# A change to a kernel

A Trainium2 kernel in raw Bass. Each change is traced through the code before it is run; then its result is given, and at the end why.

## The inputs

From the reference program:

~~~python
kernel_name = 'mk_macaron_d1_jaxref_r4_7463c1'
~~~

The reference program's inputs, by name, type and shape:

~~~text
L0_attn_x: float32 [4, 1024, 256]
L0_attn_Wq: float32 [256, 256]
L0_attn_bq: float32 [256]
L0_attn_Wk: float32 [256, 256]
L0_attn_bk: float32 [256]
L0_attn_Wv: float32 [256, 256]
L0_attn_bv: float32 [256]
L0_attn_Wo: float32 [256, 256]
L0_attn_bo: float32 [256]
L0_attn_J_attn: float32 [16, 16, 16]
L0_attn_lambda_attn: float32 []
L0_ffn_Wg: float32 [256, 8]
L0_ffn_W_in: float32 [8, 256, 1024]
L0_ffn_W_out: float32 [8, 512, 256]
~~~

## The kernel

This version passes the check below. Parts that the changes do not touch are left out, as marked.

~~~python
from contextlib import ExitStack
import concourse.bass as bass
from concourse import mybir
F32 = mybir.dt.float32
F32R = mybir.dt.float32r
BF16 = mybir.dt.bfloat16
I32 = mybir.dt.int32
ALU = mybir.AluOpType
ACT = mybir.ActivationFunctionType
AX = mybir.AxisListType
P = 128
BATCH, SEQ, D = 4, 1024, 256
TOK = BATCH * SEQ
NT = TOK // P
KD = D // P
EXP, TOPK, FF = 8, 2, 512
CAP = 1280
ST = CAP // P
KF = FF // P
NK = TOPK * NT
SLOTS = EXP * ST
ROW = 264
LN_EPS = 1e-5
CHUNKS = [(0, 512), (512, 512), (1024, 256)]
class Kit:
# ... lines 26 to 33 left out
    def part(self, eng):
        eng.sem_inc(self.step_sem("parted"), 1)
# ... lines 36 to 39 left out
    def sems_again(self, prefix, names):
        if prefix not in self.kept:
            self.kept[prefix] = self.sems(prefix, names)
        return self.kept[prefix]
    def clear_again(self, eng):
        for sems in self.kept.values():
            for sem in sems:
                eng.sem_clear(sem)
# ... lines 48 to 51 left out
def chain(kit, eng, sem):
    def link(ins):
        kit.steps[sem] = kit.steps.get(sem, 0) + 1
        ins.then_inc(kit.step_sem(sem), 1)
        eng.wait_ge(kit.step_sem(sem), kit.steps[sem])
    return link
def loop_chain(kit, eng, sem, i, steps):
    start = kit.steps.get(sem, 0)
    def link(ins):
        link.done += 1
        ins.then_inc(kit.step_sem(sem), 1)
        eng.wait_ge(kit.step_sem(sem), i * steps + (start + link.done))
# ... lines 64 to 67 left out
    kit.steps[sem] = kit.steps.get(sem, 0) + trips * steps
# ... lines 69 to 132 left out
def rstd_of(nc, link, mean, rstd, stats, tmp, root_ready, act_ready, done=1):
# ... lines 134 to 141 left out
    nc.vector.scalar_tensor_tensor(ve, a, 0.25, b, ALU.mult, ALU.add).then_inc(root_ready, 1)
# ... lines 143 to 148 left out
NIN, NOUT = KD * 2 * FF, KF * D
W_PARTS = [(z * NIN // 2, (z + 1) * NIN // 2) for z in range(2)] + [(NIN, NIN + NOUT)]
def expert_weights(kit, ctx, r):
    sb = lambda n, dt=F32: kit.sb(f"e{r}_{n}", [P, NIN + NOUT], dt, ctx)
    whole = lambda n: kit.sb(f"e{r}_{n}", [P, SLOTS], I32, ctx)
    return {"raw": sb("w_raw"), "hi": [sb(f"w_hi{u}", F32R) for u in range(2)], "lo": [sb(f"w_lo{u}", F32R) for u in range(2)],
            "token": whole("token"), "sum_row": whole("sum_row"),
            "choice": [kit.sb(f"e{r}_choice{k}", [P, SLOTS], F32, ctx) for k in range(TOPK)],
            "slots": [kit.sb(f"e{r}_slots{u}", [P, ST * ROW], F32, ctx) for u in range(2)],
            "slots_in": [kit.sems(f"e{r}_slots_in{u}", "0 1 2") for u in range(2)]}
def chunk_of(j):
    return [ci for ci, (c0, n) in enumerate(CHUNKS) if c0 <= j * P < c0 + n][0]
def gather_slots(pool, held, xn_dram, e, j):
    at = e * ST + j
    pool.indirect_dma_start(held["slots"][e % 2][:, j * ROW:(j + 1) * ROW], None, xn_dram,
                            bass.IndirectOffsetOnAxis(ap=held["token"][:, at:at + 1], axis=0)).then_inc(held["slots_in"][e % 2][chunk_of(j)], 16)
FIRST_TILES = CHUNKS[0][1] // P
def load_weights(eng, weights, w_in_dram, w_out_dram, e, sem):
    eng.dma_start(weights["raw"][:, 0:NIN].rearrange("p (k f) -> p k f", k=KD),
                  w_in_dram.rearrange("e (k p) f -> p (e k) f", p=P)[:, bass.ds(e * KD, KD), :]).then_inc(sem, 16)
    eng.dma_start(weights["raw"][:, NIN:].rearrange("p (k d) -> p k d", k=KF),
                  w_out_dram.rearrange("e (k p) d -> p (e k) d", p=P)[:, bass.ds(e * KF, KF), :]).then_inc(sem, 16)
def route(kit, c, r, x_dram, wg_dram, w_in_dram, w_out_dram, xn_dram, sum_dram, held):
    nc, x, wg = kit.nc, c["x"], c["wg"]
    CH, G = 2, NT // 4
# ... lines 174 to 179 stand in the diff
        ps = lambda n, s: kit.ps(f"r{r}_{n}", s, ctx)
        mean, rstd = sb("mean", [P, NT]), sb("rstd", [P, NT])
        tmp = [sb(f"tmp{i}", [P, NT]) for i in range(3)]
        xn = sb("xn", [P, NT * D])
        gates = sb("gates", [P, NT, ROW - D])
        xnT = [sb(f"xnT{u}", [P, KD, 4 * P]) for u in range(2)]
        lgT = [sb(f"lgT{u}", [EXP, 4 * P]) for u in range(2)]
        prob, pick = sb("prob", [P, U, EXP]), sb("pick", [P, U, EXP])
        hot, spot = (sb(n, [P, TOPK, NT, EXP]) for n in ("hot", "spot"))
        hot_bf = sb("hot_bf", [P, TOPK, NT, EXP], BF16)
        earlier = sb("earlier", [NK, NK, EXP], BF16)
        best, rk, slot, keep, column, within = (sb(n, [P, TOPK, NT]) for n in ("best", "rk", "slot", "keep", "column", "within"))
        slot_i, tile_i, within_i, number_i = (sb(n, [P, NK], I32) for n in ("slot_i", "tile_i", "within_i", "number_i"))
        number = sb("number", [P, NK])
        den, sums = sb("den", [P, U]), sb("sums", [P, NT])
        is_within = [sb(f"is_within{u}", [P, N, P], BF16) for u in range(2)]
        is_column = [sb(f"is_column{u}", [P, N, SLOTS], BF16) for u in range(2)]
        valued = [sb(f"valued{u}", [P, N, 2 * SLOTS], BF16) for u in range(2)]
        row, none = sb("row", [P, SLOTS]), sb("none", [P, SLOTS])
# ... lines 199 to 201 left out
        rank_ps, list_ps = tp[0][:, 0, :], ps("list", [P, 512])
        lg = [a[:, 0:U * EXP].rearrange("p (t e) -> p t e", e=EXP) for a in lg_ps]
# ... lines 204 to 212 stand in the diff
                if r == 0:
                    load_x(kit, c, nc.sync, x_dram)
                load_weights(nc.sync, held, w_in_dram, w_out_dram, 0, w_loaded)
                for q in range(NT // 4):
                    sp.wait_ge(normed, (q + 1) * 4)
                    sp.dma_start(xn_dram.rearrange("(t p) d -> p t d", p=P)[:, q * 4:(q + 1) * 4, 0:D],
                                 xn[:, q * 4 * D:(q + 1) * 4 * D].rearrange("p (t d) -> p t d", d=D)).then_inc(rows_out, 16)
                if r == 0:
                    clear_aside(c, nc.sync, sum_dram)
                sp.dma_start(sum_dram[0:TOK, :].rearrange("(t p) d -> p t d", p=P), x[:].rearrange("p (t d) -> p t d", d=D)).then_inc(sums_out, 16)
                sp.wait_ge(gates_ready, TOPK)
                sp.dma_start(xn_dram.rearrange("(t p) d -> p t d", p=P)[:, :, D:], gates[:]).then_inc(gates_out, 16)
                sp.wait_ge(c["zeroed"], 2 * 16)
                sp.wait_ge(sums_out, 16)
            @block.gpsimd
            def _(pool):
                link = chain(kit, pool, "pool_step")
                if r == 0:
                    build_constants(kit, c, pool, link)
# ... lines 232 to 237 stand in the diff
                for j in range(FIRST_TILES):
                    gather_slots(nc.gpsimd, held, xn_dram, 0, j)
            @block.vector
            def _(dve):
                link = chain(kit, dve, "dve_step")
                def normalize(tiles, part):
                    rstd_of(nc, link, mean[:, tiles], rstd[:, tiles], c["stats"][:, tiles, :], [a[:, tiles] for a in tmp],
                            root_ready, root_done, part + 1)
                    for t in range(NT)[tiles]:
                        nc.vector.tensor_scalar(xn[:, t * D:(t + 1) * D], x[:, t * D:(t + 1) * D], mean[:, t:t + 1],
                                                rstd[:, t:t + 1], ALU.subtract, ALU.mult).then_inc(normed, 1)
                for part, tiles in enumerate(HALVES):
# ... lines 250 to 257 left out
                def choose(i):
                    tiles = slice(i * U, (i + 1) * U)
                    wide = lambda a: a.unsqueeze(2).to_broadcast([P, U, EXP])
                    dve.wait_ge(logits_done, (i + 1) * G // CH)
                    link(nc.vector.reduce_max(den[:], lg[i], AX.X))
                    nc.vector.tensor_tensor(prob[:], lg[i], wide(den[:]), ALU.subtract).then_inc(centred, 1)
# ... lines 264 to 266 left out
                    link(nc.vector.tensor_tensor(prob[:], prob[:], wide(den[:]), ALU.mult))
                    rank = c["rank"][:].unsqueeze(1).to_broadcast([P, U, EXP])
                    for k in range(TOPK):
                        link(nc.vector.reduce_max(best[:, k, tiles], prob[:], AX.X))
                        link(nc.vector.tensor_tensor(pick[:], prob[:], wide(best[:, k, tiles]), ALU.is_ge))
                        link(nc.vector.tensor_tensor(pick[:], pick[:], rank, ALU.mult))
                        link(nc.vector.reduce_max(rk[:, k, tiles], pick[:], AX.X))
                        link(nc.vector.tensor_tensor(hot[:, k, tiles, :], rank, wide(rk[:, k, tiles]), ALU.is_equal))
                        if k == 0:
# ... lines 276 to 284 stand in the diff
                nc.vector.tensor_tensor(earlier[:], c["before_tile"][:].unsqueeze(2).to_broadcast([NK, NK, EXP]),
                                        per_tile.unsqueeze(1).to_broadcast([NK, NK, EXP]), ALU.mult).then_inc(tiles_added, 1)
                dve.wait_ge(ranked, 1)
                ranks = rank_ps.rearrange("p (k t e) -> p k t e", k=TOPK, e=EXP)
                link(nc.vector.tensor_tensor(spot[:], ranks, hot[:], ALU.mult))
# ... lines 290 to 295 left out
                link(nc.vector.scalar_tensor_tensor(column[:], rk[:], -float(ST), column[:], ALU.mult, ALU.add))
                link(nc.vector.tensor_scalar(keep[:], slot[:], float(CAP), None, ALU.is_lt))
                link(nc.vector.tensor_scalar(column[:], column[:], float(EXP * ST + SLOTS), None, ALU.add))
                link(nc.vector.tensor_tensor(column[:], column[:], keep[:], ALU.mult))
                link(nc.vector.tensor_scalar(column[:], column[:], -float(SLOTS), None, ALU.add))
                dve.wait_ge(numbered, 1)
                for z in range(PIECES):
# ... lines 303 to 316 stand in the diff
                        link(nc.vector.tensor_scalar(sums[:], sums[:], 1e-9, None, ALU.max))
                        link(nc.vector.reciprocal(sums[:], sums[:]))
                        link(nc.vector.tensor_scalar(sums[:], sums[:], 0.5, None, ALU.mult))
                        dve.wait_ge(gates_clear, 1)
                        for k in range(TOPK):
                            nc.vector.tensor_tensor(gates[:, :, k], best[:, k, :], sums[:], ALU.mult).then_inc(gates_ready, 1)
                dve.wait_ge(listed, 1)
                lane, tile = listed_ps[:, 0:SLOTS], listed_ps[:, SLOTS:]
                first, second = (a[:] for a in held["choice"])
                link(nc.vector.tensor_scalar(second, tile, float(NT + 1), None, ALU.is_ge))
                link(nc.vector.tensor_scalar(row[:], tile, float(P), -float(P), ALU.mult, ALU.add))
                link(nc.vector.tensor_tensor(row[:], row[:], lane, ALU.add))
                link(nc.vector.scalar_tensor_tensor(row[:], second, -float(TOK), row[:], ALU.mult, ALU.add))
                nc.vector.tensor_scalar(held["token"][:], row[:], 0.0, None, ALU.max).then_inc(list_ready, 1)
                link(nc.vector.tensor_scalar(none[:], tile, 0.0, None, ALU.is_equal))
                link(nc.vector.tensor_tensor(none[:], none[:], c["aside"][:], ALU.mult))
                link(nc.vector.tensor_tensor(held["sum_row"][:], row[:], none[:], ALU.add))
                link(nc.vector.tensor_scalar(first, second, -1.0, 1.0, ALU.mult, ALU.add))
            @block.scalar
            def _(act):
                if r == 0:
                    nc.scalar.dma_start(c["wg"][:], wg_dram.rearrange("(k p) e -> p k e", p=P)).then_inc(c["wg_in"], 16)
                def roots(part):
                    tiles = HALVES[part]
                    act.wait_ge(root_ready, part + 1)
                    nc.scalar.activation(rstd[:, tiles], tmp[2][:, tiles], ACT.Sqrt).then_inc(root_done, 1)
# ... lines 343 to 347 left out
                def taken(g):
# ... lines 349 to 351 left out
                    nc.scalar.copy(lgT[g % 2][:], lgT_ps[0:EXP, :]).then_inc(lgT_ready, 1)
# ... lines 353 to 355 left out
                def weights_high(z):
                    a, b = W_PARTS[z]
                    if z == 0:
                        act.wait_ge(w_loaded, 32)
                    nc.scalar.copy(held["hi"][0][:, a:b], held["raw"][:, a:b]).then_inc(w_split, 1)
# ... lines 361 to 375 left out
                for z in range(PIECES):
                    act.wait_ge(is_made, z + 1)
                    if z >= 2:
                        act.wait_ge(piece_read, z - 1)
                    nc.scalar.activation(valued[z % 2][:, :, 0:SLOTS], is_column[z % 2][:], ACT.Copy, scale=c["lane"][:, 0:1]).then_inc(lane_made, 1)
            @block.tensor
            def _(pe):
                pe.wait_ge(c["made"], 1)
                pe.wait_ge(c["wg_in"], 16)
                def transposes(g):
                    if g >= 2:
                        pe.wait_ge(xnT_ready, g - 1)
                    for v in range(4):
                        t = g * 4 + v
                        pe.wait_ge(normed, t + 1)
                        for k in range(KD):
                            last = nc.tensor.transpose(tp[g % 2][:, k, v * P:(v + 1) * P], xn[:, t * D + k * P:t * D + (k + 1) * P], c["ident"][:])
                    last.then_inc(tposed, 1)
# ... lines 394 to 400 left out
                def turn_back(g):
                    pe.wait_ge(lgT_ready, g + 1)
                    for v in range(4):
                        last = nc.tensor.transpose(lg[g // (G // CH)][:, (g * 4 + v) % U, :], lgT[g % 2][:, v * P:(v + 1) * P], c["ident"][0:EXP, 0:EXP])
# ... lines 405 to 416 left out
                for e in range(EXP):
# ... lines 418 to 420 left out
                pe.wait_ge(tiles_added, 1)
                nc.tensor.matmul(rank_ps, c["ones_bf"][0:NK, :], earlier[:].rearrange("p a e -> p (a e)"),
                                 start=False, stop=True).then_inc(ranked, 1)
# ... lines 424 to 430 stand in the diff
                        last.then_inc(piece_read, 1)
                pe.wait_ge(piece_read, PIECES)
                pe.sem_inc(listed, 1)
def experts(kit, c, r, w_in_dram, w_out_dram, xn_dram, sum_dram, held, out_dram):
    nc = kit.nc
    with ExitStack() as ctx:
        sb = lambda n, s, dt=F32: kit.sb(f"e{r}_{n}", s, dt, ctx)
        ps = lambda n, s: kit.ps(f"e{r}_{n}", s, ctx)
        w_raw, w_hi, w_lo = held["raw"], held["hi"], held["lo"]
        slots, slots_in, sum_row = held["slots"], held["slots_in"], held["sum_row"]
# ... lines 441 to 452 left out
        (w_loaded, w_split, w_rest, s_tposed, s_hi_done, s_lo_done, a_done, g_done, gelu_done, hid_done,
         h_hi_done, h_lo_done, o_done, res_ready, res_free, gate_parts, gate_ready, copied) = kit.sems_again(
            "experts", "w_loaded w_split w_rest s_tposed s_hi_done s_lo_done a_done g_done gelu_done hid_done "
            "h_hi_done h_lo_done o_done res_ready res_free gate_parts gate_ready copied")
        added = kit.sem(f"e{r}_added")
        NC, NW = len(CHUNKS), len(W_PARTS)
        w_in_at = lambda w, k, f: w[:, k * 2 * FF + f * P:k * 2 * FF + (f + 1) * P]
        w_out_at = lambda w, k: w[:, NIN + k * D:NIN + (k + 1) * D]
# ... lines 461 to 467 stand in the diff
            body(EXP // 2 - 1, 1, False)
        with nc.Block() as block:
            @block.sync
            def _(sp):
                sp.sem_inc(w_rest, NW)
                for e in range(1, EXP):
                    sp.wait_ge(w_rest, e * NW)
                    load_weights(nc.sync, held, w_in_dram, w_out_dram, e, w_loaded)
                if out_dram is not None:
                    sp.wait_ge(added, EXP * ST * 16)
# ... lines 478 to 480 left out
            def _(pool):
# ... lines 482 to 490 left out
                for j in range(FIRST_TILES, ST):
                    gather_slots(nc.gpsimd, held, xn_dram, 0, j)
                for e in range(EXP):
                    if e + 1 < EXP:
                        if e:
                            pool.wait_ge(s_tposed, e * NC)
                        for j in range(ST):
                            gather_slots(nc.gpsimd, held, xn_dram, e + 1, j)
# ... lines 499 to 501 left out
                    for ci in range(NC):
                        send(e, ci)
                pool.wait_ge(added, EXP * ST * 16)
            @block.vector
            def _(dve):
                dve.sem_inc(o_done, O0)
                def slots_lo(e, ci):
                    c0, n = CHUNKS[ci]
# ... lines 510 to 518 stand in the diff
                        dve.wait_ge(o_done, e * ST + c0 // P + O0)
                        for f in range(KF):
                            m = e * NC * KF + ci * KF + f
                            q = m_(u, ci, f) % 2
                            dve.wait_ge(gelu_done, m + 1)
                            dve.wait_ge(g_done, m + 1)
                            dve.wait_ge(h_lo_done, m + 1)
                            nc.vector.tensor_tensor(hid[q][:, 0:n], act_a[q][:, 0:n], g_ps[q][:, 0:n],
                                                    ALU.mult).then_inc(hid_done, 1)
                            dve.wait_ge(hid_done, m + 1 + HID0)
                            nc.vector.tensor_copy(h_hi[h][:, f, 0:n], hid[q][:, 0:n]).then_inc(h_hi_done, 1)
# ... lines 530 to 538 stand in the diff
                        dve.wait_ge(gate_parts, (e + 1) * TOPK)
                        dve.wait_ge(res_ready, (e + 1) * ST)
                        nc.vector.tensor_tensor(gate[u][:], by_choice[0][:], by_choice[1][:], ALU.add).then_inc(gate_ready, 1)
                    def weights_rest(z):
                        a, b = W_PARTS[z]
# ... lines 544 to 555 stand in the diff
                    hidden(2)
                    if more:
# ... lines 558 to 564 stand in the diff
                act.sem_inc(hid_done, HID0)
                act.sem_inc(h_lo_done, HID0)
                def slots_hi(e, ci):
# ... lines 568 to 576 stand in the diff
                            q = m_(u, ci, f) % 2
# ... lines 578 to 583 stand in the diff
                            act.wait_ge(res_free, e + 1)
                            act.wait_ge(gate_ready, e + 1)
# ... lines 586 to 589 left out
                    def weights_high(z):
                        a, b = W_PARTS[z]
                        if z == 0:
# ... lines 593 to 600 stand in the diff
                    if more:
                        weights_high(1)
                    results(0)
                    if more:
                        weights_high(2)
                    gelu(2)
                    if more:
                        slots_hi(e + 1, 0)
                    results(1)
                    if more:
# ... lines 611 to 617 stand in the diff
                pe.sem_inc(s_lo_done, 1)
                pe.sem_inc(res_ready, RES0)
                def transposes(e, u, tile, ci):
                    c0, n = CHUNKS[ci]
                    pe.wait_ge(slots_in[u][ci], (tile + 1) * 16 * (n // P))
                    pe.wait_ge(s_lo_done, e * NC + ci + 1)
                    for j in range(n // P):
                        for k in range(KD):
# ... lines 626 to 636 stand in the diff
                            m = e * NC * KF + ci * KF + f
                            q = m_(u, ci, f) % 2
                            pe.wait_ge(hid_done, m + 1)
                            for half, bank, done in ((0, a_ps, a_done), (KF, g_ps, g_done)):
                                terms = [(w, s, k) for k in range(KD)
                                         for w, s in ((w_hi[u], s_hi), (w_hi[u], s_lo), (w_lo[u], s_hi))]
                                for z, (w, s, k) in enumerate(terms):
                                    last = nc.tensor.matmul(bank[q][:, 0:n], w_in_at(w, k, half + f),
# ... lines 645 to 650 stand in the diff
                        pe.wait_ge(h_lo_done, e * NC * KF + (ci + 1) * KF + HID0)
                        for j in range(n // P):
# ... lines 653 to 656 left out
                            for z, (w, s, k) in enumerate(terms):
                                last = nc.tensor.matmul(o_ps[(u * ST + c0 // P + j) % 2][:, 0:D],
                                                        s[:, k, j * P:(j + 1) * P], w_out_at(w, k),
# ... lines 660 to 667 stand in the diff
                    if more:
                        transposes(e + 1, 1 - u, next_tile, 0)
                    down(1)
                    if more:
# ... lines 672 to 678 stand in the diff
    sb = lambda n, s, dt=F32: kit.sb(f"q_{n}", s, dt, ctx)
    proj = {"w": w, "raw": sb("w_raw", [P, PROJ_W + KD * P]), "loads": 3 + 2 * KD + 2 + 1,
            "hi": sb("w_hi", [P, PROJ_W + KD * P], F32R), "lo": sb("w_lo", [P, PROJ_W + KD * P], F32R),
            "bias": sb("bias", [P, 3, KD]),
            "bv": sb("bv", [P, D]), "lam": sb("lam", [P, 1])}
    proj["in"], proj["split"] = kit.sems("q", "w_in w_split")
    proj["x_in"] = kit.sems("q_x_in", "0 1 2 3")
    return proj
def load_projections(eng, proj):
    w, loaded = proj["w"], proj["in"]
    for m, name in enumerate(("WqT", "WkT", "WvT")):
        eng.dma_start(proj["raw"][:, m * KD * D:(m + 1) * KD * D].rearrange("p (k e) -> p k e", k=KD),
                      w[name].rearrange("(k p) e -> p k e", p=P)).then_inc(loaded, 16)
    for m, name in enumerate(("bq", "bk")):
        for k in range(KD):
            eng.dma_start(proj["bias"][:, m, k:k + 1], w[name][k * P:(k + 1) * P].rearrange("(p o) -> p o", o=1)).then_inc(loaded, 16)
    eng.dma_start(proj["bv"][:], w["bv"].partition_broadcast(P)).then_inc(loaded, 16)
    eng.dma_start(proj["lam"][:], w["lam"].partition_broadcast(P)).then_inc(loaded, 16)
    eng.dma_start(proj["raw"][:, PROJ_W:].rearrange("p (g e) -> p g e", g=KD),
                  w["J"].rearrange("g p e -> p g e")).then_inc(loaded, 16)
def load_group(eng, group, packs, v_dram, gi, sem):
    qp, kp, vg = group
    rows = packs.rearrange("n a (r j) c -> n (a r) (j c)", j=GH)[bass.ds(gi, 1), :, :]
    for t, to, at, n in ((qp, 0, 0, 4 * HD), (qp, 4 * HD, 0, 2 * HD), (kp, 0, 4 * HD, 2 * HD), (kp, 2 * HD, 4 * HD, 4 * HD)):
# ... lines 703 to 710 left out
def project(kit, c, proj, sum_dram, packs, v_dram, group, group_in):
    nc, x = kit.nc, c["x"]
    U = QC // P
    with ExitStack() as ctx:
# ... lines 715 to 738 left out
        def in_turn(eng, body):
            body(0, True)
            with eng.Fori(1, BATCH - 1) as b:
# ... lines 742 to 747 stand in the diff
                rows = lambda a: a.rearrange("p (t d) -> p t d", d=D)
                def reload(b):
# ... lines 750 to 753 left out
                for b in range(1, BATCH):
# ... lines 755 to 757 left out
                def body(b):
                    for half in range(2):
                        i = b * 2 + half
                        for g in range(KD):
                            def send(arrays, out):
                                for z in range(2):
                                    to = packs.rearrange("(b g) a p c -> b g p a c", g=NG)[bass.ds(b, 1), 2 * g + z, :, arrays, half * QC:(half + 1) * QC]
                                    sp.dma_start(to.rearrange("o p a c -> (o p) a c"),
                                                 pack[g][z * HALF:(z + 1) * HALF, arrays, :].bitcast(F32)).then_inc(out[g], 16)
                            sp.wait_ge(pool_lo, 6 + (i + 1) * 6 - (3 if g == 0 else 0))
                            kit.part(sp)
                            send(slice(K_HI, 8), k_out)
                            sp.wait_ge(lo_done, 2 + (i + 1) * 2 - (1 if g == 0 else 0))
                            kit.part(sp)
                            send(slice(0, K_HI), q_out)
                        sp.wait_ge(v_read, (i + 1) * U + 2)
                        for g in range(NG):
                            sp.dma_start(v_dram.rearrange("(b g) t p c -> b g t p c", g=NG)
                                         [bass.ds(b, 1), g, half * U:(half + 1) * U, :, :].rearrange("o t p c -> p (o t) c"),
                                         vals[:, :, g * GH:(g + 1) * GH, :].rearrange("p u h c -> p u (h c)")).then_inc(v_out, 16)
                with nc.sync.Fori(0, BATCH // 2) as b:
                    body(b)
                for out in q_out + k_out:
                    sp.wait_ge(out, OUTS + BATCH // 2 * 2 * OUTS)
                sp.wait_ge(v_out, 16 + BATCH // 2 * 2 * NG * 16)
# ... lines 783 to 785 left out
                for out in q_out + k_out:
                    sp.wait_ge(out, OUTS + 2 * BATCH * OUTS)
                sp.wait_ge(v_out, 16 + 2 * BATCH * NG * 16)
            @block.gpsimd
            def _(pool):
# ... lines 791 to 793 left out
                with nc.gpsimd.Fori(0, 2 * BATCH) as i:
                    for g in range(KD):
                        for n, (name, hi, lo) in enumerate((("q", Q_HI, Q_LO), ("k", K_HI, K_LO), ("tk", TK_HI, TK_LO))):
                            pool.wait_ge(hi_done, i * 10 + g * 5 + (1, 3, 4)[n])
                            nc.gpsimd.tensor_tensor(pack[g][:, lo, :], full[name][g][:], pack[g][:, hi, :].bitcast(F32),
                                                    ALU.subtract).then_inc(pool_lo, 1)
            @block.vector
            def _(dve):
                link = chain(kit, dve, "dve_step")
                def statistics(b0, b1, done):
                    for b in range(b0, b1):
                        dve.wait_ge(proj["x_in"][b], 16)
                        for t in range(b * BT, (b + 1) * BT):
                            tile_stats(nc, c, t).then_inc(stats_done, 1)
                    dve.wait_ge(stats_done, b1 * BT)
                    ts = slice(b0 * BT, b1 * BT)
                    rstd_of(nc, link, mean[:, ts], rstd[:, ts], c["stats"][:, ts, :], [a[:, ts] for a in tmp], root_ready, root_done, done)
                dve.sem_inc(tposed, 1)
                def norm(i):
                    dve.wait_ge(tposed, i + 1)
                    for u in range(U):
                        t = i * U + u
                        nc.vector.tensor_scalar(stage[u][:], x[:, bass.ds(t * D, D)],
                                                mean[:, bass.ds(t, 1)], rstd[:, bass.ds(t, 1)],
                                                ALU.subtract, ALU.mult).then_inc(normed, 1)
                def x_rest(i, half):
                    dve.wait_ge(x_hi_done, i + 1)
                    nc.vector.tensor_tensor(x_lo[half][:], tp[:], x_hi[half][:].bitcast(F32), ALU.subtract).then_inc(x_lo_done, 1)
                def splits(i, g):
                    for n, (name, to) in enumerate((("q", pack[g][:, Q_HI, :]), ("tq", tq_hi[g][:]),
# ... lines 824 to 829 left out
                        if name == "tq":
                            dve.wait_ge(hi_done, i * 10 + g * 5 + 2)
                            nc.vector.tensor_tensor(tq_lo[g][:], full["tq"][g][:], tq_hi[g][:].bitcast(F32),
                                                    ALU.subtract).then_inc(tq_rest, 1)
                def tangents(i, g):
                    dve.wait_ge(t_done, i * 2 + g + 1)
                    dve.wait_ge(lo_done, i * 2 + 2)
                    nc.vector.tensor_scalar(full["t"][g][:], t_ps[g][:], lam[:, 0:1], None, ALU.mult).then_inc(t_read, 1)
# ... lines 838 to 840 left out
                    nc.vector.tensor_tensor(pack[g][:, T_LO, :], full["t"][g][:], pack[g][:, T_HI, :].bitcast(F32),
                                            ALU.subtract).then_inc(lo_done, 1)
                def body(b, more):
                    for half in range(2):
                        i = b * 2 + half
                        go_on = more or half == 0
                        if go_on:
                            norm(i + 1)
                        splits(i, 0)
                        tangents(i, 0)
                        if go_on:
                            x_rest(i + 1, 1 - half)
                        splits(i, 1)
                        tangents(i, 1)
                        dve.wait_ge(v_out, 16 + i * NG * 16)
                        for u in range(U):
# ... lines 857 to 864 stand in the diff
                nc.vector.tensor_tensor(proj["lo"][:], proj["raw"][:], proj["hi"][:].bitcast(F32), ALU.subtract).then_inc(proj["split"], 1)
                nc.vector.tensor_scalar(proj["bias"][:, 2, :], proj["bias"][:, 0, :], 0.25, None, ALU.mult).then_inc(proj["split"], 1)
                x_rest(0, 0)
                dve.wait_ge(v_ready, 2)
                in_turn(nc.vector, body)
            @block.scalar
            def _(act):
                def roots(b0, b1, done):
                    act.wait_ge(root_ready, done)
                    ts = slice(b0 * BT, b1 * BT)
                    nc.scalar.activation(rstd[:, ts], tmp[2][:, ts], ACT.Sqrt).then_inc(root_done, 1)
# ... lines 876 to 878 left out
                def body(b, more):
                    for half in range(2):
                        i = b * 2 + half
                        for g in range(KD):
                            if g == 1 and (more or half == 0):
                                x_high(i + 1, 1 - half)
                            for m in range(2):
                                n = g * 2 + m
                                names = (("q", "tq"), ("k", "tk"))[m]
                                act.wait_ge(y_done, i * 4 + n + 1)
                                act.wait_ge(pool_lo, i * 6 + 6)
                                act.wait_ge(tq_rest, i * 2 + 2)
                                if m == 0:
                                    nc.scalar.activation(full["q"][g][:], y_ps[n % 2][:], ACT.Identity, bias=bias[:, 2, g:g + 1],
                                                         scale=0.25).then_inc(full_done, 1)
                                else:
                                    nc.scalar.activation(full["k"][g][:], y_ps[n % 2][:], ACT.Identity,
# ... lines 896 to 903 stand in the diff
                x_high(0, 0)
                in_turn(nc.scalar, body)
            @block.tensor
            def _(pe):
# ... lines 908 to 910 left out
                def split_product(out, terms, last_sem):
                    for z, (a, b) in enumerate(terms):
                        last = nc.tensor.matmul(out, a, b, start=(z == 0), stop=(z == len(terms) - 1))
                    last.then_inc(last_sem, 1)
                def transposes(i):
                    pe.wait_ge(x_lo_done, i + 1)
                    for u in range(U):
                        pe.wait_ge(normed, i * U + u + 1)
                        for k in range(KD):
                            last = nc.tensor.transpose(tp[:, k, u * P:(u + 1) * P], stage[u][:, k * P:(k + 1) * P], c["ident"][:])
                    last.then_inc(tposed, 1)
# ... lines 922 to 938 left out
                def body(b, more):
                    for half in range(2):
                        i = b * 2 + half
                        go_on = more or half == 0
                        first_products(i, half)
                        if go_on:
                            transposes(i + 1)
                        q_or_k(i, half, 1, 0)
                        tangents(i, 0)
                        q_or_k(i, half, 1, 1)
                        tangents(i, 1)
                        for u in range(U):
                            values(i, half, u)
# ... lines 952 to 960 left out
def attend(kit, c, packs, v_dram, o_dram, inv_dram, bo_dram, group, group_in):
# ... lines 962 to 974 left out
    with ExitStack() as ctx:
# ... lines 976 to 1001 left out
        SHARE = [2] * (NS * GH)
        Q, PER_GROUP, LEAD, LAG = NS * GH, GH * NU, NU, 4
# ... lines 1004 to 1012 left out
        def events(g, q):
            first = PER_GROUP * (g + 1) + LEAD + sum(SHARE[:q])
# ... lines 1015 to 1023 left out
        with nc.Block() as block:
# ... lines 1025 to 1045 left out
            def _(pool):
# ... lines 1047 to 1055 left out
                nc.gpsimd.tensor_tensor(xv, xv, bo[:].unsqueeze(1).to_broadcast([P, NT, D]), ALU.add).then_inc(bo_added, 1)
                def body(g, u):
                    for s in range(NS):
                        for z, (kt, col, q0, w, lead) in enumerate(on_diagonal(s)):
                            if z == 0:
                                pool.wait_ge(weighed, 2 + g * NS * GH + (s + 1) * GH)
                                kit.part(pool)
                            block_w = wts[(u * NS + s) % 2][:, :, col:col + P]
                            nc.gpsimd.affine_select(out=block_w, in_=block_w, compare_op=ALU.is_ge, fill=0.0, base=0,
                                                    pattern=[[0, GH], [1, P]], channel_multiplier=-1).then_inc(cleared, 1)
# ... lines 1066 to 1093 left out
            def _(act):
# ... lines 1095 to 1113 left out
                def body(g, u):
                    for s in range(NS):
                        for j in range(GH):
                            q = s * GH + j
                            act.wait_ge(scored, g * NS * GH + q + 1)
                            if j == 0:
                                act.wait_ge(mixed, g * NS + s + 1)
                            w = WIDTH[s]
                            nc.scalar.activation(wts[(u * NS + s) % 2][:, j, 0:w], s_ps[q % 2][:, 0:w], ACT.Exp).then_inc(weighed, 1)
                            if s == 2 and j == 3:
                                take(g, 0)
                            if s == 3 and j == 0:
                                store(g, 0)
                            for n, h, z in (events(g, q - 1) if q else events(g - 1, Q - 1) if g else []):
                                if z is None:
                                    row(n, h)
                            for n, h, z in events(g, q):
                                if z is None:
                                    negate(n, h)
                    take(g, 1)
                    store(g, 1)
# ... lines 1135 to 1140 left out
            def _(pe):
# ... lines 1142 to 1195 left out
                def body(g, u):
                    for s in range(NS):
                        for j in range(GH):
                            q = s * GH + j
                            to_come = events(g, q)
                            ahead(to_come[:1])
                            score(g, u, s, j)
                            ahead(to_come[1:2])
                            if s:
                                blocks = STEPS[s - 1][1]
                                when = {1: (3,), 2: (1, 3), 3: (2, 3)}[len(blocks)]
                                part = {j_: blocks[n:n + 1] if n + 1 < len(when) else blocks[n:] for n, j_ in enumerate(when)}.get(j)
                                if part:
                                    mix(g, u, s - 1, part, j == 3)
                            ahead(to_come[2:])
                    mix(g, u, NS - 1, STEPS[NS - 1][1], True)
# ... lines 1212 to 1214 left out
def project_out(kit, c, o_dram, inv_dram, wo_dram):
    nc, x = kit.nc, c["x"]
    U = QC // P
    with ExitStack() as ctx:
# ... lines 1219 to 1228 left out
        with nc.Block() as block:
            @block.sync
            def _(sp):
# ... lines 1232 to 1236 left out
                def load(b, half):
                    sp.wait_ge(averaged, b * 2 + half + 1)
                    for k in range(KD):
                        heads = bass.ds(b * HEADS + k * HK, HK)
                        sp.dma_start(o[half][:, k, :], of_heads(o_dram)[heads, 0:HD, half, :]).then_inc(o_in[half], 16)
                        sp.dma_start(inv[half][:, k, :], inv_of[heads, half:half + 1, :]
                                     .to_broadcast([HK, HD, QC])).then_inc(o_in[half], 16)
# ... lines 1244 to 1271 left out
            def _(pool):
                pool.sem_inc(y_done, 2 * U)
                with nc.gpsimd.Fori(0, BATCH) as b:
                    for half in range(2):
# ... lines 1276 to 1278 left out
                        nc.gpsimd.tensor_tensor(mean[half][:], o[half][:], inv[half][:], ALU.mult).then_inc(averaged, 1)
# ... lines 1280 to 1294 left out
def program(nc, x, w, out):
    with ExitStack() as ctx:
        kit = Kit(nc, ctx)
# ... lines 1298 to 1305 left out
        def mixture(r, out_dram):
            with ExitStack() as both:
                held = expert_weights(kit, both, r)
# ... lines 1309 to 1350 left out
~~~

## The check

Each version is built for the chip and then run in the instruction-level simulator with its race detector on. The run must end, and the outputs must be finite and agree with the reference within bounds. A version can fail by a data race, a semaphore race, a deadlock, NaN or inf, wrong values, a read of memory that it has not written, or a refusal by the build. The simulator fills memory that was never written with NaN and refuses most reads of bytes that still belong to an earlier tile. The race detector takes semaphore waits and drains, with what follows from them, as order. Queue order serves between TensorE's matmuls and transposes, except in the row-tile case below; on another engine it does not order a compute instruction's write after an earlier compute instruction's read, whatever the distance. It also counts as data races, when nothing orders them, two engines on one PSUM bank and 32-partition quadrant, reads included; two matmuls from different row tiles of one tiling mode into one bank and quadrant; and two Pool instructions in which different Q7 cores both read or both write the same 16 partitions, the cores being counted from each operand's start partition. A wait on an engine's compute instruction covers its earlier compute instructions. Most reads of SBUF or PSUM bytes last written under another tensor's name are refused, padding included.

## Change 1, to the kernel above

~~~diff
--- before.py
+++ after.py
@@ -174,6 +174,7 @@
     U = NT // CH
     PIECES = 4
     N = NK // PIECES
+    BY_POOL = 3
     HALVES = [slice(0, U), slice(U, NT)] if r == 0 else [slice(0, NT)]
     with ExitStack() as ctx:
         sb = lambda n, s, dt=F32: kit.sb(f"r{r}_{n}", s, dt, ctx)
@@ -204,9 +205,9 @@
         listed_ps, per_tile = list_ps[:, 0:2 * SLOTS], list_ps[0:NK, 2 * SLOTS:2 * SLOTS + EXP]
         stats_done = kit.sem(f"r{r}_stats_done")
         (root_ready, root_done, normed, tposed, xnT_ready, lgT_done, lgT_ready, logits_done, centred, powered, hot_ready, tiles_counted,
-         tiles_added, ranked, numbered, is_made, lane_made, within_made, column_made, piece_read, listed, list_ready, rows_out, gates_clear, gates_ready, gates_out, sums_out, w_loaded, w_split, w_rest) = kit.sems_again(
+         tiles_added, ranked, numbered, is_made, lane_made, within_made, column_made, numbers_made, piece_read, listed, list_ready, rows_out, gates_clear, gates_ready, gates_out, sums_out, w_loaded, w_split, w_rest) = kit.sems_again(
             "route", "root_ready root_done normed tposed xnT_ready lgT_done lgT_ready logits_done centred powered hot_ready tiles_counted "
-            "tiles_added ranked numbered is_made lane_made within_made column_made piece_read listed list_ready rows_out gates_clear gates_ready gates_out sums_out w_loaded w_split w_rest")
+            "tiles_added ranked numbered is_made lane_made within_made column_made numbers_made piece_read listed list_ready rows_out gates_clear gates_ready gates_out sums_out w_loaded w_split w_rest")
         with nc.Block() as block:
             @block.sync
             def _(sp):
@@ -232,6 +233,17 @@
                 nc.gpsimd.memset(gates[:], 0.0).then_inc(gates_clear, 1)
                 link(nc.gpsimd.iota(number_i[:], pattern=[[1, NK]], base=1, channel_multiplier=0))
                 nc.gpsimd.tensor_copy(number[:], number_i[:]).then_inc(numbered, 1)
+                for z, (a, b) in enumerate(W_PARTS):
+                    pool.wait_ge(w_split, z + 1)
+                    nc.gpsimd.tensor_tensor(held["lo"][0][:, a:b], held["raw"][:, a:b], held["hi"][0][:, a:b].bitcast(F32), ALU.subtract).then_inc(w_rest, 1)
+                pool.wait_ge(numbered, 1)
+                for z in range(BY_POOL):
+                    kts = slice(z * N, (z + 1) * N)
+                    pool.wait_ge(is_made, z + 1)
+                    if z >= 2:
+                        pool.wait_ge(piece_read, z - 1)
+                    nc.gpsimd.tensor_tensor(valued[z % 2][:, :, SLOTS:], is_column[z % 2][:],
+                                            number[:, kts].unsqueeze(2).to_broadcast([P, N, SLOTS]), ALU.mult).then_inc(numbers_made, 1)
                 pool.wait_ge(rows_out, 16 * (NT // 4))
                 pool.wait_ge(gates_out, 16)
                 pool.wait_ge(list_ready, 1)
@@ -276,9 +288,6 @@
                             link(nc.vector.scalar_tensor_tensor(prob[:], hot[:, 0, tiles, :], -2.0, prob[:], ALU.mult, ALU.add))
                     nc.vector.tensor_copy(hot_bf[:, :, tiles, :], hot[:, :, tiles, :]).then_inc(hot_ready, 1)
                 choose(0)
-                dve.wait_ge(w_split, len(W_PARTS))
-                nc.vector.tensor_tensor(held["lo"][0][:], held["raw"][:], held["hi"][0][:].bitcast(F32),
-                                        ALU.subtract).then_inc(w_rest, 1)
                 choose(1)
                 flat = lambda a: a[:].rearrange("p k t -> p (k t)")
                 dve.wait_ge(tiles_counted, 1)
@@ -303,14 +312,16 @@
                     kts = slice(z * N, (z + 1) * N)
                     if z >= 2:
                         dve.wait_ge(lane_made, z - 1)
+                        dve.wait_ge(numbers_made, min(z - 1, BY_POOL))
                         dve.wait_ge(piece_read, z - 1)
                     nc.vector.tensor_tensor(is_column[z % 2][:], c["spots"][:, 0:SLOTS].unsqueeze(1).to_broadcast([P, N, SLOTS]),
                                             flat(column)[:, kts].unsqueeze(2).to_broadcast([P, N, SLOTS]), ALU.is_equal).then_inc(is_made, 1)
                     nc.vector.tensor_tensor(is_within[z % 2][:], c["spots"][:].unsqueeze(1).to_broadcast([P, N, P]),
                                             flat(within)[:, kts].unsqueeze(2).to_broadcast([P, N, P]), ALU.is_equal).then_inc(within_made, 1)
-                    dve.wait_ge(is_made, z + 1)
-                    nc.vector.tensor_tensor(valued[z % 2][:, :, SLOTS:], is_column[z % 2][:],
-                                            number[:, kts].unsqueeze(2).to_broadcast([P, N, SLOTS]), ALU.mult).then_inc(column_made, 1)
+                    if z >= BY_POOL:
+                        dve.wait_ge(is_made, z + 1)
+                        nc.vector.tensor_tensor(valued[z % 2][:, :, SLOTS:], is_column[z % 2][:],
+                                                number[:, kts].unsqueeze(2).to_broadcast([P, N, SLOTS]), ALU.mult).then_inc(column_made, 1)
                     if z == 0:
                         link(nc.vector.tensor_tensor(best[:], best[:], keep[:], ALU.mult))
                         link(nc.vector.tensor_tensor(sums[:], best[:, 0, :], best[:, 1, :], ALU.add))
@@ -424,7 +435,10 @@
                 for kt in range(NK):
                     if kt % N == 0:
                         pe.wait_ge(within_made, kt // N + 1)
-                        pe.wait_ge(column_made, kt // N + 1)
+                        if kt // N < BY_POOL:
+                            pe.wait_ge(numbers_made, kt // N + 1)
+                        else:
+                            pe.wait_ge(column_made, kt // N + 1 - BY_POOL)
                         pe.wait_ge(lane_made, kt // N + 1)
                     last = nc.tensor.matmul(listed_ps, is_within[kt // N % 2][:, kt % N, :], valued[kt // N % 2][:, kt % N, :], start=(kt == 0), stop=(kt == NK - 1))
                     if kt % N == N - 1:
@@ -461,7 +475,9 @@
         HID0, O0, RES0 = 2, 2 * ST, 2 * ST
         m_ = lambda u, ci, f: (u * NC + ci) * KF + f
         def in_turn(eng, body):
-            with eng.Fori(0, EXP // 2 - 1) as i:
+            body(0, 0, True, True)
+            body(0, 1, True)
+            with eng.Fori(1, EXP // 2 - 1) as i:
                 body(i, 0, True)
                 body(i, 1, True)
             body(EXP // 2 - 1, 0, True)
@@ -510,9 +526,9 @@
                     dve.wait_ge(s_hi_done, e * NC + ci + 1)
                     nc.vector.tensor_tensor(s_lo[:, :, c0:c0 + n], tp[:, :, 0:n],
                                             s_hi[:, :, c0:c0 + n].bitcast(F32), ALU.subtract).then_inc(s_lo_done, 1)
-                def body(i, u, more):
+                def body(i, u, more, first=False):
                     e = i * 2 + u
-                    def hidden(ci):
+                    def hidden(ci, between={}):
                         n = CHUNKS[ci][1]
                         h = (u * NC + ci) % 2
                         c0 = CHUNKS[ci - 2][0] + CHUNKS[ci - 2][1] - (0 if ci >= 2 else CAP)
@@ -530,9 +546,11 @@
                             dve.wait_ge(h_hi_done, m + 1)
                             nc.vector.tensor_tensor(h_lo[h][:, f, 0:n], hid[q][:, 0:n],
                                                     h_hi[h][:, f, 0:n].bitcast(F32), ALU.subtract).then_inc(h_lo_done, 1)
-                    def gates(e, u, tile):
+                            if f in between:
+                                between[f]()
+                    def gates():
                         for ci, (c0, n) in enumerate(CHUNKS):
-                            dve.wait_ge(slots_in[u][ci], (tile + 1) * 16 * (n // P))
+                            dve.wait_ge(slots_in[u][ci], (i + 1) * 16 * (n // P))
                         for k in range(TOPK):
                             nc.vector.tensor_tensor(by_choice[k][:], slots[u][:].rearrange("p (j w) -> p j w", w=ROW)[:, :, D + k],
                                                     held["choice"][k][:, bass.ds(e * ST, ST)], ALU.mult).then_inc(gate_parts, 1)
@@ -544,12 +562,15 @@
                         dve.wait_ge(w_split, e * NW + z + 1)
                         nc.vector.tensor_tensor(w_lo[1 - u][:, a:b], w_raw[:, a:b], w_hi[1 - u][:, a:b].bitcast(F32),
                                                 ALU.subtract).then_inc(w_rest, 1)
-                    hidden(0)
-                    slots_lo(e, 2)
-                    gates(e, u, i)
+                    if first:
+                        hidden(0, {1: lambda: slots_lo(e, 1), 3: lambda: slots_lo(e, 2)})
+                    else:
+                        hidden(0)
+                        slots_lo(e, 2)
+                    between = {0: gates}
                     if more:
-                        weights_rest(0)
-                    hidden(1)
+                        between[1] = lambda: weights_rest(0)
+                    hidden(1, between)
                     if more:
                         weights_rest(1)
                         weights_rest(2)
@@ -558,7 +579,6 @@
                         slots_lo(e + 1, 0)
                         slots_lo(e + 1, 1)
                 slots_lo(0, 0)
-                slots_lo(0, 1)
                 in_turn(nc.vector, body)
             @block.scalar
             def _(act):
@@ -568,9 +588,9 @@
                     c0, n = CHUNKS[ci]
                     act.wait_ge(s_tposed, e * NC + ci + 1)
                     nc.scalar.copy(s_hi[:, :, c0:c0 + n], tp[:, :, 0:n]).then_inc(s_hi_done, 1)
-                def body(i, u, more):
+                def body(i, u, more, first=False):
                     e = i * 2 + u
-                    def gelu(ci):
+                    def gelu(ci, between={}):
                         n = CHUNKS[ci][1]
                         for f in range(KF):
                             m = e * NC * KF + ci * KF + f
@@ -578,6 +598,8 @@
                             act.wait_ge(a_done, m + 1)
                             act.wait_ge(hid_done, m + 1)
                             nc.scalar.activation(act_a[q][:, 0:n], a_ps[q][:, 0:n], ACT.Gelu).then_inc(gelu_done, 1)
+                            if f in between:
+                                between[f]()
                     def results(ci):
                         c0, n = CHUNKS[ci]
                         if ci == 0:
@@ -593,8 +615,11 @@
                             act.wait_ge(w_loaded, (e + 1) * 32)
                             act.wait_ge(o_done, e * ST + O0)
                         nc.scalar.copy(w_hi[1 - u][:, a:b], w_raw[:, a:b]).then_inc(w_split, 1)
-                    gelu(0)
-                    slots_hi(e, 2)
+                    if first:
+                        gelu(0, {1: lambda: slots_hi(e, 1), 3: lambda: slots_hi(e, 2)})
+                    else:
+                        gelu(0)
+                        slots_hi(e, 2)
                     if more:
                         weights_high(0)
                     gelu(1)
@@ -611,7 +636,6 @@
                         slots_hi(e + 1, 1)
                     results(2)
                 slots_hi(0, 0)
-                slots_hi(0, 1)
                 in_turn(nc.scalar, body)
             @block.tensor
             def _(pe):
@@ -626,11 +650,11 @@
                             at = (c0 // P + j) * ROW + k * P
                             last = nc.tensor.transpose(tp[:, k, j * P:(j + 1) * P], slots[u][:, at:at + P], c["ident"][:])
                     last.then_inc(s_tposed, 1)
-                def body(i, u, more):
+                def body(i, u, more, first=False):
                     e = i * 2 + u
-                    def up(ci):
+                    def up(ci, between={}):
                         c0, n = CHUNKS[ci]
-                        pe.wait_ge(s_lo_done, e * NC + ci + 2)
+                        pe.wait_ge(s_lo_done, e * NC + (1 if ci == 0 else ci + 2))
                         if ci == 0:
                             pe.wait_ge(w_rest, (e + 1) * NW)
                         for f in range(KF):
@@ -645,6 +669,8 @@
                                                             s[:, k, c0:c0 + n], start=(z == 0),
                                                             stop=(z == len(terms) - 1))
                                 last.then_inc(done, 1)
+                            if f in between:
+                                transposes(e, u, i, between[f])
                     def down(ci):
                         c0, n = CHUNKS[ci]
                         h = (u * NC + ci) % 2
@@ -660,8 +686,11 @@
                                                         start=(z == 0), stop=(z == len(terms) - 1))
                             last.then_inc(o_done, 1)
                     next_tile = i + u
-                    up(0)
-                    transposes(e, u, i, 2)
+                    if first:
+                        up(0, {1: 1, 3: 2})
+                    else:
+                        up(0)
+                        transposes(e, u, i, 2)
                     up(1)
                     down(0)
                     up(2)
@@ -672,7 +701,6 @@
                         transposes(e + 1, 1 - u, next_tile, 1)
                     down(2)
                 transposes(0, 0, 0, 0)
-                transposes(0, 0, 0, 1)
                 in_turn(nc.tensor, body)
 PROJ_W = 3 * KD * D
 def projections(kit, ctx, w):
@@ -742,6 +770,7 @@
                 body(b, True)
             body(BATCH - 1, False)
         BT = NT // BATCH
+        LATER = [(1, 2), (2, BATCH)]
         with nc.Block() as block:
             @block.sync
             def _(sp):
@@ -857,8 +886,8 @@
                             dve.wait_ge(v_done, i * U + u + 1)
                             nc.vector.tensor_tensor(vals[:, u, :, 0:HD], v_ps[u % 2][:, 0:D].rearrange("p (h c) -> p h c", c=HD),
                                                     bv[:].rearrange("p (h c) -> p h c", c=HD), ALU.add).then_inc(v_read, 1)
-                        if type(b) is int and b == 0 and half == 0:
-                            statistics(1, BATCH, 2)
+                        if type(b) is int and b == 0:
+                            statistics(*LATER[half], 2 + half)
                 statistics(0, 1, 1)
                 norm(0)
                 dve.wait_ge(proj["split"], 1)
@@ -896,8 +925,8 @@
                                                          bias=bias[:, 1, g:g + 1]).then_inc(full_done, 1)
                                 nc.scalar.activation(full[names[1]][g][:], y_ps[n % 2][:], ACT.Tanh,
                                                      bias=bias[:, m, g:g + 1]).then_inc(full_done, 1)
-                        if type(b) is int and b == 0 and half == 0:
-                            roots(1, BATCH, 2)
+                        if type(b) is int and b == 0:
+                            roots(*LATER[half], 2 + half)
                 roots(0, 1, 1)
                 act.wait_ge(proj["in"], proj["loads"] * 16)
                 nc.scalar.copy(proj["hi"][:], proj["raw"][:]).then_inc(proj["split"], 1)
~~~

### Trace

1. The hunks in order:
- Route constants: `BY_POOL = 3`.
- Route semaphores: `numbers_made` joins both name lists.
- Route Pool: `held["lo"][0]` in three parts (`w_rest`), then `valued[z % 2][:, :, SLOTS:]` for z = 0..2 (`numbers_made`).
- Route DVE: the `lo` subtraction and its `w_split` wait go; there is a new `numbers_made` wait; `column_made` is incremented only at z = 3.
- Route PE: the waits divide between `numbers_made` and `column_made`.
- Experts `in_turn`: expert 0 is peeled with `first=True`, and the loop starts at 1.
- Experts DVE: `between` hooks; `slots_lo(0, 1)` moves into `hidden(0)`; `gates` and `weights_rest(0)` move into `hidden(1)`.
- Experts ACT: `slots_hi(0, 1)` moves into `gelu(0)`.
- Experts PE: the `s_lo_done` wait of `up` changes; the transposes of chunks 1 and 2 move into `up(0)`; `transposes(0, 0, 0, 1)` goes from the prologue.
- Project: `LATER` splits statistics and roots over two halves.

2. Pool `lo`. Operands are F32 and bitcast F32R in SBUF and the output is F32R, a form that Pool already runs in `pack[g][:, lo, :]`. The Trainium skill's GPSIMD reference bars PSUM, and none is touched. Part z waits for `w_split` z + 1, which ACT increments after writing `hi[0][:, a:b]`; ACT's z = 0 waits for `w_loaded` 32, so `raw` has landed. Does anyone need the old single `w_rest`? No printed wait in route names it; lines left out could. Completion of `lo` is covered when PE waits for `numbers_made`, since Pool's later products follow the three subtractions.

3. Pool products. `number` was written by Pool, and `pool.wait_ge(numbered, 1)` precedes its reads, so nothing rests on queue order between Q7 cores. At z = 0 and 1, Pool waits for `is_made` 1 and 2. At z = 2, it waits for `is_made` 3 and `piece_read` 1, so PE has left `valued[0]`. The columns written are disjoint from ACT's `0:SLOTS`.

4. DVE reuse of `is_column`. At z = 2 the wait is `numbers_made` min(1, 3) = 1: Pool has read `is_column[0]`. At z = 3 it is 2: Pool has read `is_column[1]` and written `valued[1]`. `piece_read` 2 clears PE's read of `valued[1]`, and `is_made` 4 precedes the DVE product. PE at pieces 0, 1 and 2 waits for `numbers_made` 1, 2 and 3; at piece 3 it waits for `column_made` 4 - 3 = 1, exactly the one increment. No cycle appears: Pool's `w_split` waits lean on ACT and SP, not on later Pool work.

5. Experts PE, first trip. Initial counts: `pe.sem_inc(s_lo_done, 1)` makes `s_lo_done` 1. `transposes(0, 0, 0, 0)` waits for `s_lo_done` 0 + 0 + 1 = 1, met by that seed, and writes `tp`. Next is `body(0, 0, True, True)`, hence `up(0, {1: 1, 3: 2})`.

6. Does `up(0)` of expert 0 wait until chunk 0 has been split? Its wait is `e * NC + (1 if ci == 0 else ci + 2)` = 1. That is again the PE's own seed. The old value was 0 + 0 + 2 = 2, the seed plus DVE's increment from `slots_lo(0, 0)`, which itself follows `s_hi_done` 1 from ACT. The old prologue also ran `transposes(0, 0, 0, 1)`, which waits for 0 + 1 + 1 = 2; that call is gone too.

7. Could another wait before the first matmul close it? `w_rest` ≥ NW = 3 is met by SP's `sem_inc(w_rest, NW)` without any DVE expert work. `hid_done` ≥ m + 1 = 1 is met by `act.sem_inc(hid_done, HID0)`, value 2. Neither follows from the chunk 0 split. The first terms are `(w_hi[u], s_hi)` and `(w_hi[u], s_lo)` over `s[:, k, c0:c0 + n]` = columns 0..511. ACT writes those columns of `s_hi` only after `s_tposed` 1, and DVE writes `s_lo` after that. PE goes straight from the last transpose to these matmuls at f = 0. f = 1 needs `hid_done` 2, also seeded. The first wait for `s_lo_done` 2 stands in `transposes(0, 0, 0, 1)`, called after f = 1. PE's reads for f = 0 and f = 1 are unordered with both writes.

8. Later experts: does the same wait leave them open? For e = 1, `up(0)` waits for 3 + 1 = 4, one short of the chunk 0 split at 5. But PE has already issued `transposes(e + 1, 1 - u, next_tile, 1)` in the previous body, which waits for 3 + 1 + 1 = 5. So expert 1 and all later ones are ordered; only the peeled expert 0 is exposed. Chunks 1 and 2 of expert 0 wait for 3 and 4, which are correct.

9. Remaining expert hooks. After f = 1, PE transposes chunk 1, ACT runs `slots_hi(0, 1)` and DVE `slots_lo(0, 1)`; each sits after its own f = 1, and PE's f = 2 needs only `hid_done` 3 = 2 + 1, from f = 0. No cycle. Chunk 2 at f = 3 follows likewise. `gates` after f = 0 of `hidden(1)` waits for `res_ready` (e + 1)·ST against a seed of 2·ST, so expert 0 passes. `weights_rest(0)` follows ACT's `weights_high(0)`, issued before `gelu(1)`.

10. Project. QC is 4 tiles and BT 8. At b = 0, half 0, statistics cover tiles 8..15 with root count 2; half 1 covers 16..31 with count 3. ACT calls `roots` with the same counts. `norm(2)`, tiles 8..11, comes in half 1, after the first part; `norm(4)`, tiles 16..19, comes at b = 1. The order holds.

11. Forecast: the route handoff, project split and hook order all close. The peeled expert's `up(0)` does not: its wait of 1 is met by the seed, so PE reads `s_hi` and `s_lo` with nothing ordering ACT's and DVE's writes. The missing order exists on every schedule and should be reported as a data race. The same early read may instead be refused as unwritten or foreign bytes, which is the nearest alternative.

Verdict before the run: it fails with a data race (chance of passing: 3 in 100).

### Result

The version read memory that it had not written, or went out of bounds.

~~~text
RuntimeError: Attempt to read data for sbuf tensor e0_s_hi (id: 72) accessed memory that's potentially conflicting with
  - r0_mean (line 37, 
~~~

## Trying a fix

Steps 6 and 7 found this fault: `up(0)` passes on the PE's seed 1, so `e0_s_hi` is read where `r0_mean`'s bytes remain. The message is cut after "line 37". The repair needs `s_lo_done` 2; chunks 1 and 2 already wait correctly.

~~~diff
--- before.py
+++ after.py
@@ -655,5 +655,5 @@
                     def up(ci, between={}):
                         c0, n = CHUNKS[ci]
-                        pe.wait_ge(s_lo_done, e * NC + (1 if ci == 0 else ci + 2))
+                        pe.wait_ge(s_lo_done, e * NC + ci + 2)
                         if ci == 0:
                             pe.wait_ge(w_rest, (e + 1) * NW)
~~~

At expert 0 the wait becomes 2: the seed plus `slots_lo(0, 0)`, which follows ACT's copy. Both stand in the prologues before any hook, so no cycle forms. Chunks 1 and 2 still wait for 3 and 4, given by hooks inside `up(0)`, and expert 1 waits for 5. The remaining risk is a second fault that the first one hid, in the route handoff or the moved gates; their printed counts close, so passing is likely. Chance of passing: 90 in 100.

The patched version passed the check.

The run confirms that the restored wait lets the whole version pass; the patched version was not run on a chip. It cures the fault and gives up only the early start on unsplit data, keeping the peel and hooks. No hunk was tested alone. The forecast's "given by hooks inside `up(0)`" is false: counts 3 and 4 come from `slots_lo`, hooked in `hidden(0)`.

## Why change 1 failed

The rule is the check's own: most reads of SBUF or PSUM bytes last written under another tensor's name are refused. Before change 1, `up(0)` waited for 2, and the prologue's `transposes(0, 0, 0, 1)` asked for 2 as well.

The fault is also real on a chip (not run): the Trainium skill's architecture page says engines run in parallel and order only through semaphores, so the matmul could multiply stale routing data.

The trace in hindsight. Steps 5 to 7 reached the cause; step 11 chose the wrong class. It reasoned that the missing order "exists on every schedule and should be reported as a data race", and left the refusal of foreign bytes as "the nearest alternative". It did not ask what `s_hi` held at that moment.

This is the first use of `s_hi` in expert 0, and its only writer shown for these columns, ACT's `nc.scalar.copy(s_hi[:, :, c0:c0 + n], ...)`, cannot start before the PE's last transpose increments `s_tposed`. The PE's read therefore likely comes before the copy has finished. The bytes could then hold only another tensor's data or nothing, which the check's stated rule refuses at the read.

Step 8 holds on a recount: the wait of 4 falls short of the split at 5, and the transposes' wait for 5 covers it. The trace named no second fault, and the patched version's pass shows none.

To carry over. When a change lowers a wait on a seeded semaphore or peels a first trip, subtract the seed and see whether the real increment that follows the needed write is still required, by this wait or by another one before the access. If the unordered access is the buffer's first read, ask what its bytes hold then, since a refused read may be reported before a race.
